# Table phase reworked: GpSimd centres whole chunks, the reciprocal deviation is applied when tables leave PSUM, and table stores move to the sync queue

A Trainium2 kernel in raw Bass, reviewed for correctness before it was run.

## The reference

~~~python
import numpy as np
import jax
import jax.numpy as jnp
def _softmax(x, axis=-1):
    return jax.nn.softmax(x, axis=axis)
def _gelu(x):
    return jax.nn.gelu(x, approximate=True)
def _silu(x):
    return jax.nn.silu(x)
def _sigmoid(x):
    return jax.nn.sigmoid(x)
def _layernorm(x, axis=-1, eps=1e-05):
    m = jnp.mean(x, axis=axis, keepdims=True)
    v = jnp.var(x, axis=axis, keepdims=True)
    return (x - m) / jnp.sqrt(v + eps)
def _scatter_add(tgt, idx, src, axis=0):
    return tgt.at[idx].add(src)
def _segment_sum(src, seg, n):
    return jax.ops.segment_sum(src, seg, n)
kernel_name = 'mk_gnn_preln_d1_gnn_r8_d2d58e'
def setup_inputs(seed: int=0):
    np.random.seed(seed)
    _w = jnp.asarray
    def _rec_inputs():
        import jax
        import jax.numpy as jnp
        _gk = jax.random.key(seed)
        x = -0.000202 + 1 * jax.random.normal(jax.random.fold_in(_gk, 1), (12500, 128), jnp.float32)
        src = jax.random.randint(jax.random.fold_in(_gk, 2), (200000,), 0, 12500, jnp.int32)
        dst = jax.random.randint(jax.random.fold_in(_gk, 3), (200000,), 0, 12500, jnp.int32)
        _o = jnp.argsort(dst, stable=True)
        src = src[_o]
        dst = dst[_o]
        edge_attr_128 = 0.000133148 + 1.00009 * jax.random.normal(jax.random.fold_in(_gk, 12), (200000, 128), jnp.float32)
        return (x, src, dst, edge_attr_128)
    x, src, dst, edge_attr_128 = _rec_inputs()
    def _L0_gnn_setup():
        import jax, jax.numpy as jnp
        import numpy as np
        N_NODES = 6250
        N_EDGES = 100000
        H = 128
        LN_EPS = 1e-05
        def _layernorm(h, gamma, beta):
            mu = jnp.mean(h, axis=-1, keepdims=True)
            var = jnp.mean(jnp.square(h - mu), axis=-1, keepdims=True)
            return gamma * (h - mu) * jax.lax.rsqrt(var + LN_EPS) + beta
        key = jax.random.key(seed)
        ks = jax.random.split(key, 8)
        x = jax.random.normal(ks[0], (N_NODES, H), dtype=jnp.float32)
        senders = jax.random.randint(ks[1], (N_EDGES,), 0, N_NODES, dtype=jnp.int32)
        receivers = jax.random.randint(ks[2], (N_EDGES,), 0, N_NODES, dtype=jnp.int32)
        edge_feat = jax.random.normal(ks[3], (N_EDGES, H), dtype=jnp.float32)
        lim = 1.0 / np.sqrt(3 * H)
        W1 = jax.random.uniform(ks[4], (3 * H, H), minval=-lim, maxval=lim, dtype=jnp.float32)
        b1 = jax.random.uniform(ks[5], (H,), minval=-lim, maxval=lim, dtype=jnp.float32)
        ln_gamma = jnp.ones((H,), dtype=jnp.float32)
        ln_beta = jnp.zeros((H,), dtype=jnp.float32)
        return {'x': x, 'senders': senders, 'receivers': receivers, 'edge_feat': edge_feat, 'W1': W1, 'b1': b1, 'ln_gamma': ln_gamma, 'ln_beta': ln_beta}
    _L0_gnn_all = _L0_gnn_setup()
    _L0_gnn_in = {k: v for k, v in _L0_gnn_all.items() if k in ('W1', 'b1', 'ln_gamma', 'ln_beta')}
    del _L0_gnn_all
    return {'x': x, 'src': src, 'dst': dst, 'edge_attr_128': edge_attr_128, 'L0_gnn_W1': _L0_gnn_in['W1'], 'L0_gnn_b1': _L0_gnn_in['b1'], 'L0_gnn_ln_gamma': _L0_gnn_in['ln_gamma'], 'L0_gnn_ln_beta': _L0_gnn_in['ln_beta']}
def reference(x, src, dst, edge_attr_128, L0_gnn_W1, L0_gnn_b1, L0_gnn_ln_gamma, L0_gnn_ln_beta):
    import jax
    import jax.numpy as jnp
    def _L0_gnn_ref(x, senders, receivers, edge_feat, W1, b1, ln_gamma, ln_beta):
        import jax, jax.numpy as jnp
        import numpy as np
        N_NODES = 6250
        N_EDGES = 100000
        H = 128
        LN_EPS = 1e-05
        def _layernorm(h, gamma, beta):
            mu = jnp.mean(h, axis=-1, keepdims=True)
            var = jnp.mean(jnp.square(h - mu), axis=-1, keepdims=True)
            return gamma * (h - mu) * jax.lax.rsqrt(var + LN_EPS) + beta
        cat = jnp.concatenate((x[senders], x[receivers], edge_feat), axis=-1)
        msg = jax.nn.relu(cat @ W1 + b1)
        aggr = jax.ops.segment_sum(msg, receivers, num_segments=x.shape[0])
        h = aggr + x
        return _layernorm(h, ln_gamma, ln_beta)
    h = jnp.maximum(_layernorm(x, axis=-1), 0.0)
    x = x + _L0_gnn_ref(h, src, dst, edge_attr_128, L0_gnn_W1, L0_gnn_b1, L0_gnn_ln_gamma, L0_gnn_ln_beta)
    return x
_drawn_inputs = setup_inputs
def setup_inputs(seed=0):
    import zlib
    import numpy as np
    out = dict(_drawn_inputs(seed))
    spreads = {'L0_gnn_ln_gamma': (1.0, 0.2), 'L0_gnn_ln_beta': (0.0, 0.1)}
    factors = {}
    for name, (base, spread) in spreads.items():
        noise = np.random.default_rng([zlib.crc32(name.encode()), seed]).standard_normal(out[name].shape)
        drawn = base * np.exp(spread * noise) if base else spread * noise
        out[name] = jnp.asarray(drawn.astype(out[name].dtype))
    for name, factor in factors.items():
        out[name] = (out[name] * factor).astype(out[name].dtype)
    return out
~~~

## The kernel before

This version passed the check below.

Parts that the change does not touch are left out, as marked.

~~~python
from contextlib import ExitStack
import concourse.bass as bass
from concourse import mybir
F32 = mybir.dt.float32
I32 = mybir.dt.int32
ALU = mybir.AluOpType
ACT = mybir.ActivationFunctionType
AX = mybir.AxisListType
P = 128
H = 128
EPS = 1e-5
SUB = 4
GROUP = P * SUB
UNROLL = 4
WIN = 64
LEAD = 128
AHEAD = 5
WIDE = 512
CHUNK = 7
DVE_BLOCKS = 3
def past(value, n):
    return not isinstance(value, int) or value >= n
def build(nc, x, src, dst, edge_attr, w1, b1, gamma, beta, out):
    N, E = x.shape[0], edge_attr.shape[0]
    BLOCKS = -(-N // P)
    LAST_ROWS = N - (BLOCKS - 1) * P
    FULL_GROUPS = E // GROUP
    GROUPS = -(-E // GROUP)
    ROUNDS = -(-GROUPS // UNROLL)
    TAIL_START = E - GROUP
    TAIL_DONE = (FULL_GROUPS * GROUP - TAIL_START) // SUB
    QUADS = 4
    ROWS = -(-GROUPS // QUADS)
    ID_ROWS = QUADS * ROWS
    PER_GROUP = P // UNROLL
    CHUNKS = BLOCKS // CHUNK
    ALL_BLOCKS = ROUNDS - 1 + AHEAD
    WIDES = -(-(BLOCKS * P) // WIDE)
    ID_LOADS = 2 + ROWS - (FULL_GROUPS - (QUADS - 1) * ROWS)
    LEFT = GROUPS - (ROUNDS - 1) * UNROLL
# ... lines 41 to 44 left out
    table_a = nc.dram_tensor("table_a", (BLOCKS * P, H), F32)
    table_b = nc.dram_tensor("table_b", (ALL_BLOCKS * P, H), F32)
    ctx = ExitStack()
    with ctx:
        def sb(name, shape, dt=F32):
            return ctx.enter_context(nc.sbuf_tensor(name, shape, dt))
        def bank(name):
            return ctx.enter_context(nc.psum_tensor(name, [P, 512], F32))
        def sem(name):
            return ctx.enter_context(nc.semaphore(name))
# ... lines 55 to 59 left out
        base_i = sb("base_i", [1, ID_ROWS], I32)
        scale_all = sb("scale_all", [P, ALL_BLOCKS])
        shift_all = sb("shift_all", [P, ALL_BLOCKS])
        ident = sb("ident", [P, P])
        ones = sb("ones", [P, P])
        zeros = sb("zeros", [P, P])
        eps = sb("eps", [P, 1])
        count = sb("count", [P, WIDE])
        w_a = sb("w_a", [P, H])
        w_b = sb("w_b", [P, H])
        w_c = sb("w_c", [P, H])
        b1_all = sb("b1_all", [P, H])
        gamma_all = sb("gamma_all", [P, H])
        beta_all = sb("beta_all", [P, H])
        flag = sb("flag", [1, 1], I32)
        normal = sb("normal", [P, 2, CHUNK, H])
        h_cols = sb("h_cols", [P, 2, CHUNK, P])
        a_out = sb("a_out", [P, 2, CHUNK, H])
        b_first = sb("b_first", [P, AHEAD, H])
        halves = sb("halves", [P, CHUNK, 6])
        pair_sum = sb("pair_sum", [P, CHUNK, 2])
        pair_gap = sb("pair_gap", [P, CHUNK])
        gap_sq = sb("gap_sq", [P, CHUNK])
        four_var = sb("four_var", [P, CHUNK])
        deviation = sb("deviation", [P, CHUNK])
        ids_at = ALL_BLOCKS * P - 4 * QUADS * GROUP
        ids_i = aggr[:, ids_at:ids_at + 2 * QUADS * GROUP].bitcast(I32).rearrange(
# ... lines 87 to 119 left out
        ps_turn = [[ps_edge[0], ps_edge[1]], [ps_hot[0], ps_hot[1]]]
        ps_tab = [[ps_pre[0], ps_pre[1]], [ps_sum, ps_fin]]
        ps_ids = [[ps_pre[0], ps_pre[1], ps_sum, ps_fin], [ps_edge[0], ps_edge[1], ps_hot[0], ps_hot[1]]]
        s_weights = sem("s_weights")
        s_ids = [sem("s_ids_src"), sem("s_ids_dst")]
        s_x = [sem("s_x0"), sem("s_x1")]
        s_pad = sem("s_pad")
        s_const = sem("s_const")
        s_cast = [sem("s_cast_src"), sem("s_cast_dst")]
        s_range = sem("s_range")
        s_diag = sem("s_diag")
        s_ids_turned = sem("s_ids_turned")
        s_ids_kept = sem("s_ids_kept")
        s_plan = sem("s_plan")
        s_plan_kept = sem("s_plan_kept")
        s_planned = sem("s_planned")
        s_vec = sem("s_vec")
        s_var = sem("s_var")
        s_dev = sem("s_dev")
        s_norm = sem("s_norm")
        s_normal_dve = sem("s_normal_dve")
        s_normal_pool = sem("s_normal_pool")
        s_turned = sem("s_turned")
        s_h_cols = sem("s_h_cols")
        s_tab = sem("s_tab")
        s_a_kept = sem("s_a_kept")
        s_a_stored = [sem("s_a_stored0"), sem("s_a_stored1")]
        s_b_first = sem("s_b_first")
        s_b_first_kept = sem("s_b_first_kept")
        s_b_stored = sem("s_b_stored")
        s_zero = sem("s_zero")
        s_gate_pool = sem("s_gate_pool")
        s_gate_dve = sem("s_gate_dve")
        s_edges = [sem(f"s_edges{u}") for u in range(UNROLL)]
        s_b_win = [sem(f"s_b_win{u}") for u in range(UNROLL)]
# ... lines 155 to 194 left out
        block = ctx.enter_context(nc.Block())
        def node_rows(tensor, c):
            return tensor[bass.ds(c * (CHUNK * P), CHUNK * P), :].rearrange("(b p) f -> p b f", p=P)
        def group_rows(start):
            return edge_attr[bass.ds(start, GROUP), :].rearrange("(p k) f -> p (k f)", p=P)
        def start_of(i, u):
            if isinstance(i, int) and i * UNROLL + u >= FULL_GROUPS:
                return TAIL_START
            return i * (UNROLL * GROUP) + u * GROUP
        def x_block(b):
            return x_all[:, bass.ds(b, 1), :].rearrange("p o f -> p (o f)")
        def before(i, u):
# ... lines 207 to 210 left out
        def _(sp):
            def load_x(c, par):
                if not isinstance(c, int) or c < CHUNKS - 1:
                    sp.dma_start(x_all[:, bass.ds(c * CHUNK, CHUNK), :], node_rows(x, c)).then_inc(s_x[par], 16)
                else:
                    first = (CHUNKS - 1) * CHUNK
                    sp.dma_start(x_all[:, first:BLOCKS - 1, :],
                                 x[first * P:(BLOCKS - 1) * P, :].rearrange("(b p) f -> p b f", p=P)
                                 ).then_inc(s_x[par], 16)
                    sp.wait_ge(s_pad, 1)
                    sp.dma_start(x_all[0:LAST_ROWS, BLOCKS - 1, :], x[(BLOCKS - 1) * P:N, :]
                                 ).then_inc(s_x[par], 16)
            def load_ids(a, ids):
                full = FULL_GROUPS - (QUADS - 1) * ROWS
# ... lines 225 to 230 left out
                for r in range(full, ROWS):
                    sp.dma_start(ids_i[r:r + 1, a, QUADS - 1, :],
                                 ids[TAIL_START:E].rearrange("(r e) -> r e", r=1)).then_inc(s_ids[a], 16)
            load_x(0, 0)
            load_ids(1, dst)
            load_x(1, 1)
            load_ids(0, src)
            sp.dma_start(w_a[:, :], w1[0:H, :]).then_inc(s_weights, 16)
            sp.dma_start(w_b[:, :], w1[H:2 * H, :]).then_inc(s_weights, 16)
            sp.dma_start(w_c[:, :], w1[2 * H:3 * H, :]).then_inc(s_weights, 16)
            for tile, row in ((b1_all, b1), (gamma_all, gamma), (beta_all, beta)):
                sp.dma_start(tile[:, :], row.rearrange("(o f) -> o f", o=1).to_broadcast([P, H])
                             ).then_inc(s_weights, 16)
            with sp.Fori(1, CHUNKS // 2 - 1) as pair:
                for par in range(2):
                    sp.wait_ge(s_x[par], pair * 16)
                    load_x(pair * 2 + par, par)
            for par in range(2):
                sp.wait_ge(s_x[par], (CHUNKS // 2 - 1) * 16)
                load_x(CHUNKS - 2 + par, par)
            sp.wait_ge(s_planned, 3)
            crooked = sp.value_load(flag[0:1, 0:1], min_val=0, max_val=ID_ROWS)
            with sp.If(crooked < 1):
                def step(i, u):
                    g = i * UNROLL + u
                    if past(i, 1):
                        sp.wait_ge(s_edge_turned, g - UNROLL + 1)
                    sp.dma_start(edges[:, u, :], group_rows(start_of(i, u))).then_inc(s_edges[u], 16)
                    if past(i, 1):
                        sp.wait_ge(s_pre, g - UNROLL + 1)
                    if u == 0:
                        sp.wait_ge(s_b_stored, 16 if isinstance(i, int) and i < 2 else (i - 1) * 16)
                    base = sp.value_load(base_i[0:1, bass.ds(g, 1)], min_val=0, max_val=N - 1)
                    sp.dma_start(b_win[0:WIN, u, :], table_b[bass.ds(base, WIN), :]).then_inc(s_b_win[u], 16)
                sp.wait_ge(s_zero, 1)
                for i in range(3):
                    for u in range(UNROLL):
                        step(i, u)
                with sp.Fori(3, ROUNDS - 1) as i:
                    for u in range(UNROLL):
                        step(i, u)
                    sp.wait_ge(s_out, i - 2)
                    sp.dma_start(out[bass.ds((i - 3) * P, P), :], out_rows[:, :]).then_inc(s_out_stored, 16)
                for u in range(LEFT):
                    step(ROUNDS - 1, u)
# ... lines 276 to 281 left out
            with sp.Else():
                def load(g, start):
                    sp.wait_ge(g_turned, g)
                    sp.dma_start(edges[:, 0, :], group_rows(start)).then_inc(g_edges, 16)
                with sp.Fori(0, FULL_GROUPS) as g:
                    load(g, g * GROUP)
                load(FULL_GROUPS, TAIL_START)
                with sp.Fori(0, BLOCKS - 1) as b:
                    sp.wait_ge(s_out, b + 1)
                    sp.dma_start(out[bass.ds(b * P, P), :], out_rows[:, :]).then_inc(s_out_stored, 16)
                sp.wait_ge(s_out, BLOCKS)
                sp.dma_start(out[(BLOCKS - 1) * P:N, :], out_rows[0:LAST_ROWS, :]).then_inc(s_out_stored, 16)
                sp.wait_ge(s_out_stored, BLOCKS * 16)
        def normalise(eng, c, par, k):
            b = c * CHUNK + k
            return eng.tensor_scalar(normal[:, par, k, :], x_block(b), scale_all[:, bass.ds(b, 1)],
                                     shift_all[:, bass.ds(b, 1)], ALU.mult, ALU.add)
        @block.gpsimd
        def _(pool):
            pool.memset(ident[:, :], 0.0).then_inc(s_const, 1)
            pool.memset(ones[:, :], 1.0).then_inc(s_const, 1)
            pool.iota(even[:, :], pattern=[[ROWS * PER_GROUP, QUADS]], base=0, channel_multiplier=PER_GROUP,
                      allow_small_or_imprecise_dtypes=True).then_inc(s_const, 1)
            pool.memset(eps[:, :], EPS).then_inc(s_const, 1)
            pool.wait_ge(s_const, 4)
            pool.affine_select(out=ident[:, :], in_=ident[:, :], compare_op=ALU.not_equal, fill=1.0,
                               base=0, pattern=[[-1, P]], channel_multiplier=1).then_inc(s_const, 1)
            pool.memset(x_all[:, BLOCKS - 1:ALL_BLOCKS, :], 0.0).then_inc(s_pad, 1)
            pool.iota(count[:, :], pattern=[[1, WIDE]], base=0, channel_multiplier=0,
                      allow_small_or_imprecise_dtypes=True)
            pool.memset(scale_all[:, BLOCKS:ALL_BLOCKS], 0.0)
            pool.memset(shift_all[:, BLOCKS:ALL_BLOCKS], 0.0)
            pool.memset(zeros[:, :], 0.0)
            pool.memset(b_win[:, :, :], 0.0)
            pool.memset(onehot[:, :, :, :], 0.0).then_inc(s_zero, 1)
            def chunk(c, par):
                pool.wait_ge(s_norm, c + 1)
                if past(c, 2):
                    pool.wait_ge(s_turned, c - 1)
                for k in range(DVE_BLOCKS, CHUNK):
                    ins = normalise(pool, c, par, k)
                ins.then_inc(s_normal_pool, 1)
            chunk(0, 0)
            chunk(1, 1)
            with pool.Fori(1, CHUNKS // 2) as pair:
                for par in range(2):
                    chunk(pair * 2 + par, par)
            pool.wait_ge(s_planned, 3)
            crooked = pool.value_load(flag[0:1, 0:1], min_val=0, max_val=ID_ROWS)
            for par in range(2):
                pool.wait_ge(s_a_stored[par], (CHUNKS // 2) * 16)
            with pool.If(crooked < 1):
                def step(i, u):
# ... lines 335 to 338 left out
                    for k in range(SUB):
                        pool.indirect_dma_start(
                            a_rows[:, u, k, :], None, table_a[:, :],
                            bass.IndirectOffsetOnAxis(ap=picks[:, u, k:k + 1], axis=0),
                        ).then_inc(s_a_rows[u][k], 16)
# ... lines 344 to 350 left out
            with pool.Else():
                pool.wait_ge(s_b_stored, (BLOCKS - AHEAD + 1) * 16)
                with pool.Fori(0, GROUPS) as g:
                    pool.wait_ge(g_picks, (g + 1) * 2)
# ... lines 355 to 366 left out
        def _(pe):
            pe.wait_ge(s_const, 5)
            def turn_ids(a):
                pe.wait_ge(s_cast[a], 1)
                for q in range(QUADS):
                    for k in range(SUB):
                        mm = pe.transpose(ps_ids[a][q][:, k * ROWS:(k + 1) * ROWS],
                                          ids_f[0:ROWS, a, q, k::SUB], ident[0:ROWS, 0:ROWS])
                    mm.then_inc(s_ids_turned, 1)
            turn_ids(1)
# ... lines 377 to 379 left out
            for q in range(QUADS):
                pe.matmul(ps_sum[:, q * ROWS:(q + 1) * ROWS], ones[0:ROWS, :], diagonal[0:ROWS, q, 0:ROWS],
                          start=True, stop=True)
            for q in range(QUADS):
                mm = pe.matmul(ps_fin[0:1, 0:1], bad[0:ROWS, q:q + 1], ones[0:ROWS, 0:1],
                               start=(q == 0), stop=(q == QUADS - 1))
            mm.then_inc(s_plan, 1)
            pe.wait_ge(s_weights, 96)
            def turn_chunk(c, par):
                pe.wait_ge(s_normal_dve, c + 1)
                pe.wait_ge(s_normal_pool, c + 1)
                if past(c, 2):
                    pe.wait_ge(s_h_cols, c - 1)
                for k in range(CHUNK):
                    mm = pe.transpose(ps_turn[par][k // 4][:, (k % 4) * P:(k % 4 + 1) * P],
                                      normal[:, par, k, :], ident[:, :])
                mm.then_inc(s_turned, 1)
            def table_chunk(c, par):
                pe.wait_ge(s_h_cols, c + 1)
                if past(c, 2):
                    pe.wait_ge(s_a_kept, c - 1)
                for k in range(CHUNK):
                    mm = pe.matmul(ps_tab[par][k // 4][:, (k % 4) * H:(k % 4 + 1) * H],
                                   h_cols[:, par, k, :], w_a[:, :], start=True, stop=True)
                mm.then_inc(s_tab, 1)
            turn_chunk(0, 0)
            turn_chunk(1, 1)
            table_chunk(0, 0)
            pe.wait_ge(s_plan_kept, 1)
            for k in range(AHEAD):
                mm = pe.matmul(ps_tab[1][k // 4][:, (k % 4) * H:(k % 4 + 1) * H],
                               h_cols[:, 0, k, :], w_b[:, :], start=True, stop=True)
            mm.then_inc(s_b_first, 1)
            pe.wait_ge(s_b_first_kept, 1)
            with pe.Fori(1, CHUNKS // 2) as pair:
                for par in range(2):
                    turn_chunk(pair * 2 + par, par)
                    table_chunk(pair * 2 + par - 1, 1 - par)
            table_chunk(CHUNKS - 1, 1)
            pe.wait_ge(s_planned, 3)
            crooked = pe.value_load(flag[0:1, 0:1], min_val=0, max_val=ID_ROWS)
            pe.wait_ge(s_h_cols, CHUNKS)
            pe.wait_ge(s_a_kept, CHUNKS)
            def turn_total(b):
                pe.wait_ge(s_staged, b + 1)
                if past(b, 1):
                    pe.wait_ge(s_total, b)
                pe.transpose(ps_total, staged[:, :], ident[:, :]).then_inc(s_fin_turned, 1)
            def turn_hb(j):
                pe.wait_ge(s_hb, j + 1)
                if past(j, 1):
                    pe.wait_ge(s_b_kept, j)
                pe.transpose(ps_hb, hb_rows[:, :], ident[:, :]).then_inc(s_hb_turned, 1)
            def table_b_block(j):
                pe.wait_ge(s_hb_cols, j + 1)
# ... lines 435 to 502 left out
            with pe.Else():
# ... lines 504 to 507 left out
                with pe.Fori(0, GROUPS) as g:
# ... lines 509 to 518 left out
                    mm.then_inc(g_pre, 1)
                    with pe.Fori(0, WIDES) as w:
                        pe.wait_ge(g_msg, g + 1)
                        pe.wait_ge(g_hot, g * WIDES + w + 1)
# ... lines 523 to 526 left out
                        mm.then_inc(g_sum, 1)
                with pe.Fori(0, BLOCKS) as b:
                    turn_total(b)
        @block.scalar
        def _(act):
            act.wait_ge(s_const, 5)
            def deviate_chunk(c):
                act.wait_ge(s_var, c + 1)
                if past(c, 1):
                    act.wait_ge(s_norm, c)
                act.activation(deviation[:, :], four_var[:, :], ACT.Sqrt, bias=eps[:, 0:1], scale=0.25
                               ).then_inc(s_dev, 1)
            def h_columns(c, par):
                act.wait_ge(s_turned, c + 1)
                if past(c, 2):
                    act.wait_ge(s_tab, c - 1)
                act.activation(h_cols[:, par, 0:4, :].rearrange("p b n -> p (b n)"), ps_turn[par][0][:, :], ACT.Relu)
                act.activation(h_cols[:, par, 4:CHUNK, :].rearrange("p b n -> p (b n)"),
                               ps_turn[par][1][:, 0:(CHUNK - 4) * P], ACT.Relu).then_inc(s_h_cols, 1)
            def keep_a(c, par, half):
                act.wait_ge(s_tab, c + 1)
                if past(half, 1):
                    act.wait_ge(s_a_stored[par], half * 16)
                for m in range(2):
                    nb = min(4, CHUNK - 4 * m)
                    ins = act.activation(a_out[:, par, 4 * m:4 * m + nb, :].rearrange("p b f -> p (b f)"),
                                         ps_tab[par][m][:, 0:nb * H], ACT.Copy)
                ins.then_inc(s_a_kept, 1)
                act.wait_ge(s_a_kept, c + 1)
                act.dma_start(node_rows(table_a, c), a_out[:, par, :, :]).then_inc(s_a_stored[par], 16)
            deviate_chunk(0)
            for a, ids, at in ((1, dst_f, 0), (0, src_f, QUADS)):
                if a == 0:
                    act.wait_ge(s_ids[0], ID_LOADS * 16)
                    act.activation(ids_f[0:ROWS, 0, :, :], ids_i[0:ROWS, 0, :, :], ACT.Copy).then_inc(s_cast[0], 1)
                for q in range(QUADS):
                    act.wait_ge(s_ids_turned, at + q + 1)
                    act.activation(ids[:, q * ROWS:(q + 1) * ROWS, :].rearrange("p r k -> p k r"),
                                   ps_ids[a][q][:, 0:SUB * ROWS].rearrange("p (k r) -> p k r", k=SUB),
                                   ACT.Copy).then_inc(s_ids_kept, 1)
            deviate_chunk(1)
            h_columns(0, 0)
            deviate_chunk(2)
            h_columns(1, 1)
            keep_a(0, 0, 0)
            act.wait_ge(s_b_first_kept, 1)
            act.dma_start(table_b[0:AHEAD * P, :].rearrange("(b p) f -> p b f", p=P), b_first[:, :, :]
                          ).then_inc(s_b_stored, 16)
            with act.Fori(1, CHUNKS // 2 - 1) as pair:
                for par in range(2):
                    c = pair * 2 + par
                    deviate_chunk(c + 1)
                    h_columns(c, par)
                    keep_a(c - 1, 1 - par, pair - 1 + par)
            c = CHUNKS - 2
            deviate_chunk(c + 1)
            h_columns(c, 0)
            keep_a(c - 1, 1, CHUNKS // 2 - 2)
            h_columns(c + 1, 1)
            keep_a(c, 0, CHUNKS // 2 - 1)
            keep_a(c + 1, 1, CHUNKS // 2 - 1)
            act.wait_ge(s_planned, 3)
            crooked = act.value_load(flag[0:1, 0:1], min_val=0, max_val=ID_ROWS)
# ... lines 590 to 592 left out
            def stage(b):
                if past(b, 1):
                    act.wait_ge(s_fin_turned, b)
                    act.wait_ge(s_total, b)
                act.activation(staged[:, :], aggr[:, bass.ds(b * P, P)], ACT.Copy).then_inc(s_staged, 1)
                h_of(h_again[:, :], b).then_inc(s_h_again, 1)
            def deviate(b):
# ... lines 600 to 603 left out
            def h_ahead(j):
                if past(j, 1):
                    act.wait_ge(s_hb_turned, j)
                h_of(hb_rows[:, :], j + AHEAD).then_inc(s_hb, 1)
            def store_b(j):
                act.wait_ge(s_b_kept, j + 1)
                act.dma_start(table_b[bass.ds((j + AHEAD) * P, P), :], b_rows[:, :]).then_inc(s_b_stored, 16)
            with act.If(crooked < 1):
                def columns(i, u):
                    g = i * UNROLL + u
                    act.wait_ge(s_edge_turned, g + 1)
                    if past(g, 2):
                        act.wait_ge(s_pre, g - 1)
                    act.activation(edge_cols[:, u % 2, :], ps_edge[u % 2][:, :], ACT.Copy).then_inc(s_edge_cols, 1)
                    act.wait_ge(s_hot_turned, g + 1)
                    act.activation(onehot_cols[:, u % 2, :], ps_hot[u % 2][:, :], ACT.Copy).then_inc(s_hot_cols, 1)
                def relu(i, u):
                    act.wait_ge(s_z, i * UNROLL + u + 1)
# ... lines 622 to 649 left out
            with act.Else():
                with act.Fori(0, BLOCKS - AHEAD) as j:
                    h_ahead(j)
                    store_b(j)
                with act.Fori(0, GROUPS) as g:
                    act.wait_ge(g_turned, g + 1)
                    act.activation(edge_cols[:, 0, :], ps_edge[0][:, :], ACT.Copy).then_inc(g_cols, 1)
                    act.wait_ge(g_z2, g + 1)
                    act.activation(msg[:, 0, :, :], msg[:, 0, :, :], ACT.Relu).then_inc(g_msg, 1)
                act.wait_ge(g_added, GROUPS * WIDES)
                with act.Fori(0, BLOCKS) as b:
                    stage(b)
                    deviate(b)
        @block.vector
        def _(dve):
            def statistics(c, par, half):
                loads = 1 if not isinstance(c, int) or c < CHUNKS - 1 else 2
                dve.wait_ge(s_x[par], (half + loads) * 16)
                for k in range(CHUNK):
                    ins = dve.bn_stats(halves[:, k, :], x_block(c * CHUNK + k))
                ins.then_inc(s_vec, 1)
                dve.wait_ge(s_vec, c * 4 + 1)
                if past(c, 1):
                    dve.wait_ge(s_norm, c)
                dve.tensor_tensor(pair_gap[:, :], halves[:, :, 1], halves[:, :, 4], ALU.subtract).then_inc(s_vec, 1)
                dve.tensor_tensor(pair_sum[:, :, :], halves[:, :, 1:3], halves[:, :, 4:6], ALU.add)
                dve.wait_ge(s_vec, c * 4 + 2)
                dve.tensor_tensor(gap_sq[:, :], pair_gap[:, :], pair_gap[:, :], ALU.mult).then_inc(s_vec, 1)
                dve.wait_ge(s_vec, c * 4 + 3)
                if past(c, 1):
                    dve.wait_ge(s_dev, c)
                dve.scalar_tensor_tensor(out=four_var[:, :], in0=pair_sum[:, :, 1], scalar=4.0 / H,
                                         in1=gap_sq[:, :], op0=ALU.mult, op1=ALU.add).then_inc(s_var, 1)
            def scale_and_shift(c):
                at = bass.ds(c * CHUNK, CHUNK)
                dve.wait_ge(s_dev, c + 1)
                dve.reciprocal(scale_all[:, at], deviation[:, :]).then_inc(s_vec, 1)
                dve.wait_ge(s_vec, c * 4 + 4)
                dve.scalar_tensor_tensor(out=shift_all[:, at], in0=pair_sum[:, :, 0], scalar=-0.5,
                                         in1=scale_all[:, at], op0=ALU.mult, op1=ALU.mult).then_inc(s_norm, 1)
            def chunk(c, par):
                dve.wait_ge(s_norm, c + 1)
                if past(c, 2):
                    dve.wait_ge(s_turned, c - 1)
                for k in range(DVE_BLOCKS):
                    ins = normalise(dve, c, par, k)
                ins.then_inc(s_normal_dve, 1)
            statistics(0, 0, 0)
            dve.wait_ge(s_ids[1], ID_LOADS * 16)
            dve.tensor_copy(ids_f[0:ROWS, 1, :, :], ids_i[0:ROWS, 1, :, :]).then_inc(s_cast[1], 1)
            scale_and_shift(0)
            chunk(0, 0)
            dve.wait_ge(s_cast[1], 1)
            dve.tensor_reduce(lowest[0:ROWS, :], ids_f[0:ROWS, 1, :, :], AX.X, ALU.min).then_inc(s_range, 1)
            dve.tensor_reduce(highest[0:ROWS, :], ids_f[0:ROWS, 1, :, :], AX.X, ALU.max).then_inc(s_range, 1)
            statistics(1, 1, 0)
            dve.wait_ge(s_range, 2)
            dve.wait_ge(s_const, 5)
            for q in range(QUADS):
                ins = dve.tensor_scalar(diagonal[0:ROWS, q, 0:ROWS], ident[0:ROWS, 0:ROWS], lowest[0:ROWS, q:q + 1],
                                        None, ALU.mult)
            ins.then_inc(s_diag, 1)
            dve.tensor_tensor(highest[0:ROWS, :], highest[0:ROWS, :], lowest[0:ROWS, :], ALU.subtract
                              ).then_inc(s_range, 1)
            dve.tensor_tensor(even[0:ROWS, :], lowest[0:ROWS, :], even[0:ROWS, :], ALU.subtract
                              ).then_inc(s_range, 1)
            dve.wait_ge(s_range, 4)
            dve.tensor_scalar(highest[0:ROWS, :], highest[0:ROWS, :], float(WIN), None, ALU.is_ge
                              ).then_inc(s_range, 1)
            dve.tensor_tensor(even[0:ROWS, :], even[0:ROWS, :], even[0:ROWS, :], ALU.mult).then_inc(s_range, 1)
            dve.wait_ge(s_range, 6)
            dve.scalar_tensor_tensor(out=bad[0:ROWS, :], in0=even[0:ROWS, :], scalar=float(LEAD * LEAD),
                                     in1=highest[0:ROWS, :], op0=ALU.is_gt, op1=ALU.max).then_inc(s_diag, 1)
            scale_and_shift(1)
            chunk(1, 1)
            statistics(2, 0, 1)
            scale_and_shift(2)
            dve.wait_ge(s_plan, 1)
            dve.tensor_copy(base_i[:, :], ps_sum[0:1, 0:ID_ROWS]).then_inc(s_planned, 1)
            dve.tensor_copy(flag[:, :], ps_fin[0:1, 0:1]).then_inc(s_planned, 1)
            dve.tensor_copy(base_all[:, :], ps_sum[:, 0:ID_ROWS]).then_inc(s_plan_kept, 1)
            dve.wait_ge(s_ids_kept, QUADS)
            dve.memset(dst_f[0:TAIL_DONE, FULL_GROUPS, :], -1.0).then_inc(s_planned, 1)
            dve.wait_ge(s_b_first, 1)
            dve.wait_ge(s_weights, 96)
            for m, nb in enumerate((4, AHEAD - 4)):
                ins = dve.tensor_tensor(b_first[:, 4 * m:4 * m + nb, :],
                                        ps_tab[1][m][:, 0:nb * H].rearrange("p (b f) -> p b f", b=nb),
                                        b1_all[:, :].unsqueeze(1).to_broadcast([P, nb, H]), ALU.add)
            ins.then_inc(s_b_first_kept, 1)
            with dve.Fori(1, CHUNKS // 2 - 1) as pair:
                chunk(pair * 2, 0)
                statistics(pair * 2 + 1, 1, pair)
                scale_and_shift(pair * 2 + 1)
                chunk(pair * 2 + 1, 1)
                statistics(pair * 2 + 2, 0, pair + 1)
                scale_and_shift(pair * 2 + 2)
            chunk(CHUNKS - 2, 0)
            statistics(CHUNKS - 1, 1, CHUNKS // 2 - 1)
            scale_and_shift(CHUNKS - 1)
            chunk(CHUNKS - 1, 1)
            dve.wait_ge(s_planned, 3)
            crooked = dve.value_load(flag[0:1, 0:1], min_val=0, max_val=ID_ROWS)
            dve.wait_ge(s_zero, 1)
            dve.wait_ge(s_ids_kept, 2 * QUADS)
            def hb_columns(j):
                dve.wait_ge(s_hb_turned, j + 1)
                if past(j, 1):
                    dve.wait_ge(s_b_tab, j)
                dve.tensor_copy(hb_cols[:, :], ps_hb).then_inc(s_hb_cols, 1)
            def keep_b(j):
                dve.wait_ge(s_b_tab, j + 1)
                dve.wait_ge(s_b_stored, (j + 1) * 16)
                dve.tensor_tensor(b_rows[:, :], ps_b, b1_all[:, :], ALU.add).then_inc(s_b_kept, 1)
            def add_h(b):
                dve.wait_ge(s_fin_turned, b + 1)
                dve.wait_ge(s_h_again, b + 1)
                if past(b, 1):
                    dve.wait_ge(s_o_vec, b * 5)
                dve.tensor_tensor(total[:, :], ps_total, h_again[:, :], ALU.add).then_inc(s_total, 1)
                dve.wait_ge(s_total, b + 1)
                dve.bn_stats(o_halves[:, :], total[:, :]).then_inc(s_o_vec, 1)
# ... lines 772 to 774 left out
            def finish(b):
                dve.wait_ge(s_o_dev, b + 1)
                dve.reciprocal(o_scale[:, :], o_dev[:, :]).then_inc(s_o_vec, 1)
                if past(b, 1):
                    dve.wait_ge(s_out_stored, b * 16)
                dve.wait_ge(s_o_vec, b * 5 + 2)
                dve.tensor_scalar(out_rows[:, :], total[:, :], o_moments[:, 0:1], o_scale[:, 0:1],
                                  ALU.subtract, ALU.mult).then_inc(s_o_vec, 1)
                dve.wait_ge(s_o_vec, b * 5 + 3)
                dve.tensor_tensor(out_rows[:, :], out_rows[:, :], gamma_all[:, :], ALU.mult).then_inc(s_o_vec, 1)
                dve.wait_ge(s_o_vec, b * 5 + 4)
                dve.tensor_tensor(out_rows[:, :], out_rows[:, :], beta_all[:, :], ALU.add).then_inc(s_o_vec, 1)
                dve.wait_ge(s_o_vec, b * 5 + 5)
                dve.tensor_tensor(out_rows[:, :], out_rows[:, :], x_block(b), ALU.add).then_inc(s_out, 1)
            with dve.If(crooked < 1):
                def pick(i, u):
# ... lines 791 to 801 left out
                def add_a(i, u):
# ... lines 803 to 808 left out
                    dve.tensor_tensor(msg[:, u % 2, :, :].rearrange("p k f -> p (k f)"), ps_pre[u % 2][:, :],
                                      a_rows[:, u, :, :].rearrange("p k f -> p (k f)"), ALU.add).then_inc(s_z, 1)
                def add_sums(i, u):
                    g = i * UNROLL + u
# ... lines 813 to 816 left out
                    at = aggr[:, bass.ds(base, WIN)]
                    dve.tensor_tensor(at, ps_sums[u % 2], at, ALU.add).then_inc(s_added, 1)
                def clear(j):
                    dve.tensor_copy(aggr[:, bass.ds((j + AHEAD) * P, P)], zeros[:, :])
# ... lines 821 to 842 left out
                dve.tensor_tensor(dst_f[:, :, :], dst_f[:, :, :],
                                  base_all[:, :].unsqueeze(2).to_broadcast([P, ID_ROWS, SUB]),
                                  ALU.subtract).then_inc(s_rel, 1)
                dve.memset(aggr[:, 0:AHEAD * P], 0.0)
                dve.wait_ge(s_rel, 1)
# ... lines 848 to 859 left out
            with dve.Else():
# ... lines 861 to 864 left out
                with dve.Fori(0, GROUPS) as g:
# ... lines 866 to 869 left out
                    dve.tensor_copy(picks[:, 0, :], senders).then_inc(g_picks, 1)
                    dve.tensor_scalar(picks[:, 1, :], receivers, 0.0, None, ALU.max).then_inc(g_picks, 1)
                    dve.wait_ge(g_pre, g + 1)
                    for k in range(2 * SUB):
# ... lines 874 to 876 left out
                    dve.tensor_tensor(z, ps_pre[0][:, :], a_rows[:, 0, :, :].rearrange("p k f -> p (k f)"),
                                      ALU.add).then_inc(g_z, 1)
                    dve.wait_ge(g_z, g + 1)
                    dve.tensor_tensor(z, z, a_rows[:, 1, :, :].rearrange("p k f -> p (k f)"), ALU.add
                                      ).then_inc(g_z2, 1)
                    with dve.Fori(0, WIDES) as w:
                        dve.wait_ge(g_added, g * WIDES + w)
                        dve.wait_ge(g_rel, g * WIDES + w)
                        for k in range(SUB):
                            ins = dve.tensor_scalar(onehot[:, k, :, :].rearrange("p k n -> p (k n)"), count[:, :],
                                                    receivers[:, k:k + 1], None, ALU.is_equal)
                        ins.then_inc(g_hot, 1)
                        dve.wait_ge(g_hot, g * WIDES + w + 1)
                        dve.tensor_scalar(receivers, receivers, -float(WIDE), None, ALU.add).then_inc(g_rel, 1)
                        dve.wait_ge(g_sum, g * WIDES + w + 1)
                        at = aggr[:, bass.ds(w * WIDE, WIDE)]
                        dve.tensor_tensor(at, ps_sum[:, :], at, ALU.add).then_inc(g_added, 1)
                with dve.Fori(0, BLOCKS) as b:
                    add_h(b)
                    finish(b)
_INS = ["x", "src", "dst", "edge_attr_128", "L0_gnn_W1", "L0_gnn_b1", "L0_gnn_ln_gamma", "L0_gnn_ln_beta"]
def kernel(**inputs):
# ... lines 899 to 904 left out
    for name in _INS:
        a = _np.ascontiguousarray(inputs[name])
        arrays[f"in_{name}"] = a
        args.append(nc.dram_tensor(f"in_{name}", a.shape, _mybir.dt.from_np(a.dtype), kind="ExternalInput").ap())
    shape = inputs["x"].shape
    args.append(nc.dram_tensor("out_0", shape, _mybir.dt.float32, kind="ExternalOutput").ap())
# ... lines 911 to 914 left out
~~~

## The change

The layer norm's positive scale commutes with relu and with the matmul, so the table phase can transpose `x - mean` and multiply by `scale_all` when the product leaves PSUM. GpSimd does the centring in one broadcast subtract per chunk, which frees VectorE from normalising blocks and takes the reciprocal off the path to the transposes. VectorE and ScalarE share the scaled evacuation, one PSUM bank each. The stores of `table_a` go to the SP queue, interleaved with the x loads, which run `X_LEAD` pairs ahead.

~~~diff
--- before.py
+++ after.py
@@ -13,12 +13,12 @@
 GROUP = P * SUB
 UNROLL = 4
 WIN = 64
 LEAD = 128
+X_LEAD = 3
 AHEAD = 5
 WIDE = 512
 CHUNK = 7
-DVE_BLOCKS = 3
 def past(value, n):
     return not isinstance(value, int) or value >= n
 def build(nc, x, src, dst, edge_attr, w1, b1, gamma, beta, out):
     N, E = x.shape[0], edge_attr.shape[0]
@@ -71,9 +71,10 @@
         b1_all = sb("b1_all", [P, H])
         gamma_all = sb("gamma_all", [P, H])
         beta_all = sb("beta_all", [P, H])
         flag = sb("flag", [1, 1], I32)
-        normal = sb("normal", [P, 2, CHUNK, H])
+        centred = sb("centred", [P, 2, CHUNK, H])
+        mean = sb("mean", [P, CHUNK])
         h_cols = sb("h_cols", [P, 2, CHUNK, P])
         a_out = sb("a_out", [P, 2, CHUNK, H])
         b_first = sb("b_first", [P, AHEAD, H])
         halves = sb("halves", [P, CHUNK, 6])
@@ -135,15 +136,16 @@
         s_planned = sem("s_planned")
         s_vec = sem("s_vec")
         s_var = sem("s_var")
         s_dev = sem("s_dev")
+        s_mean = sem("s_mean")
+        s_scale = sem("s_scale")
         s_norm = sem("s_norm")
-        s_normal_dve = sem("s_normal_dve")
-        s_normal_pool = sem("s_normal_pool")
+        s_centred = sem("s_centred")
         s_turned = sem("s_turned")
         s_h_cols = sem("s_h_cols")
         s_tab = sem("s_tab")
-        s_a_kept = sem("s_a_kept")
+        s_a_kept = [sem("s_a_kept_dve"), sem("s_a_kept_act")]
         s_a_stored = [sem("s_a_stored0"), sem("s_a_stored1")]
         s_b_first = sem("s_b_first")
         s_b_first_kept = sem("s_b_first_kept")
         s_b_stored = sem("s_b_stored")
@@ -240,15 +242,28 @@
             sp.dma_start(w_c[:, :], w1[2 * H:3 * H, :]).then_inc(s_weights, 16)
             for tile, row in ((b1_all, b1), (gamma_all, gamma), (beta_all, beta)):
                 sp.dma_start(tile[:, :], row.rearrange("(o f) -> o f", o=1).to_broadcast([P, H])
                              ).then_inc(s_weights, 16)
-            with sp.Fori(1, CHUNKS // 2 - 1) as pair:
+            def next_x(pair, par):
+                sp.wait_ge(s_x[par], pair * 16)
+                load_x(pair * 2 + par, par)
+            def store_a(pair, par):
+                for kept in s_a_kept:
+                    sp.wait_ge(kept, pair * 2 + par + 1)
+                sp.dma_start(node_rows(table_a, pair * 2 + par), a_out[:, par, :, :]).then_inc(s_a_stored[par], 16)
+            for pair in range(1, X_LEAD):
                 for par in range(2):
-                    sp.wait_ge(s_x[par], pair * 16)
-                    load_x(pair * 2 + par, par)
+                    next_x(pair, par)
+            with sp.Fori(0, CHUNKS // 2 - 1 - X_LEAD) as pair:
+                for par in range(2):
+                    store_a(pair, par)
+                    next_x(pair + X_LEAD, par)
             for par in range(2):
-                sp.wait_ge(s_x[par], (CHUNKS // 2 - 1) * 16)
-                load_x(CHUNKS - 2 + par, par)
+                store_a(CHUNKS // 2 - 1 - X_LEAD, par)
+                next_x(CHUNKS // 2 - 1, par)
+            with sp.Fori(CHUNKS // 2 - X_LEAD, CHUNKS // 2) as pair:
+                for par in range(2):
+                    store_a(pair, par)
             sp.wait_ge(s_planned, 3)
             crooked = sp.value_load(flag[0:1, 0:1], min_val=0, max_val=ID_ROWS)
             with sp.If(crooked < 1):
                 def step(i, u):
@@ -291,12 +306,8 @@
                     sp.dma_start(out[bass.ds(b * P, P), :], out_rows[:, :]).then_inc(s_out_stored, 16)
                 sp.wait_ge(s_out, BLOCKS)
                 sp.dma_start(out[(BLOCKS - 1) * P:N, :], out_rows[0:LAST_ROWS, :]).then_inc(s_out_stored, 16)
                 sp.wait_ge(s_out_stored, BLOCKS * 16)
-        def normalise(eng, c, par, k):
-            b = c * CHUNK + k
-            return eng.tensor_scalar(normal[:, par, k, :], x_block(b), scale_all[:, bass.ds(b, 1)],
-                                     shift_all[:, bass.ds(b, 1)], ALU.mult, ALU.add)
         @block.gpsimd
         def _(pool):
             pool.memset(ident[:, :], 0.0).then_inc(s_const, 1)
             pool.memset(ones[:, :], 1.0).then_inc(s_const, 1)
@@ -314,14 +325,14 @@
             pool.memset(zeros[:, :], 0.0)
             pool.memset(b_win[:, :, :], 0.0)
             pool.memset(onehot[:, :, :, :], 0.0).then_inc(s_zero, 1)
             def chunk(c, par):
-                pool.wait_ge(s_norm, c + 1)
+                pool.wait_ge(s_mean, c + 1)
                 if past(c, 2):
                     pool.wait_ge(s_turned, c - 1)
-                for k in range(DVE_BLOCKS, CHUNK):
-                    ins = normalise(pool, c, par, k)
-                ins.then_inc(s_normal_pool, 1)
+                pool.tensor_tensor(centred[:, par, :, :], x_all[:, bass.ds(c * CHUNK, CHUNK), :],
+                                   mean[:, :].unsqueeze(2).to_broadcast([P, CHUNK, H]), ALU.subtract
+                                   ).then_inc(s_centred, 1)
             chunk(0, 0)
             chunk(1, 1)
             with pool.Fori(1, CHUNKS // 2) as pair:
                 for par in range(2):
@@ -385,20 +396,20 @@
                                start=(q == 0), stop=(q == QUADS - 1))
             mm.then_inc(s_plan, 1)
             pe.wait_ge(s_weights, 96)
             def turn_chunk(c, par):
-                pe.wait_ge(s_normal_dve, c + 1)
-                pe.wait_ge(s_normal_pool, c + 1)
+                pe.wait_ge(s_centred, c + 1)
                 if past(c, 2):
                     pe.wait_ge(s_h_cols, c - 1)
                 for k in range(CHUNK):
                     mm = pe.transpose(ps_turn[par][k // 4][:, (k % 4) * P:(k % 4 + 1) * P],
-                                      normal[:, par, k, :], ident[:, :])
+                                      centred[:, par, k, :], ident[:, :])
                 mm.then_inc(s_turned, 1)
             def table_chunk(c, par):
                 pe.wait_ge(s_h_cols, c + 1)
                 if past(c, 2):
-                    pe.wait_ge(s_a_kept, c - 1)
+                    for kept in s_a_kept:
+                        pe.wait_ge(kept, c - 1)
                 for k in range(CHUNK):
                     mm = pe.matmul(ps_tab[par][k // 4][:, (k % 4) * H:(k % 4 + 1) * H],
                                    h_cols[:, par, k, :], w_a[:, :], start=True, stop=True)
                 mm.then_inc(s_tab, 1)
@@ -418,9 +429,10 @@
             table_chunk(CHUNKS - 1, 1)
             pe.wait_ge(s_planned, 3)
             crooked = pe.value_load(flag[0:1, 0:1], min_val=0, max_val=ID_ROWS)
             pe.wait_ge(s_h_cols, CHUNKS)
-            pe.wait_ge(s_a_kept, CHUNKS)
+            for kept in s_a_kept:
+                pe.wait_ge(kept, CHUNKS)
             def turn_total(b):
                 pe.wait_ge(s_staged, b + 1)
                 if past(b, 1):
                     pe.wait_ge(s_total, b)
@@ -532,9 +544,9 @@
             act.wait_ge(s_const, 5)
             def deviate_chunk(c):
                 act.wait_ge(s_var, c + 1)
                 if past(c, 1):
-                    act.wait_ge(s_norm, c)
+                    act.wait_ge(s_scale, c)
                 act.activation(deviation[:, :], four_var[:, :], ACT.Sqrt, bias=eps[:, 0:1], scale=0.25
                                ).then_inc(s_dev, 1)
             def h_columns(c, par):
                 act.wait_ge(s_turned, c + 1)
@@ -546,15 +558,13 @@
             def keep_a(c, par, half):
                 act.wait_ge(s_tab, c + 1)
                 if past(half, 1):
                     act.wait_ge(s_a_stored[par], half * 16)
-                for m in range(2):
-                    nb = min(4, CHUNK - 4 * m)
-                    ins = act.activation(a_out[:, par, 4 * m:4 * m + nb, :].rearrange("p b f -> p (b f)"),
-                                         ps_tab[par][m][:, 0:nb * H], ACT.Copy)
-                ins.then_inc(s_a_kept, 1)
-                act.wait_ge(s_a_kept, c + 1)
-                act.dma_start(node_rows(table_a, c), a_out[:, par, :, :]).then_inc(s_a_stored[par], 16)
+                act.wait_ge(s_scale, c + 1)
+                for k in range(4, CHUNK):
+                    ins = act.activation(a_out[:, par, k, :], ps_tab[par][1][:, (k - 4) * H:(k - 3) * H],
+                                         ACT.Copy, scale=scale_all[:, bass.ds(c * CHUNK + k, 1)])
+                ins.then_inc(s_a_kept[1], 1)
             deviate_chunk(0)
             for a, ids, at in ((1, dst_f, 0), (0, src_f, QUADS)):
                 if a == 0:
                     act.wait_ge(s_ids[0], ID_LOADS * 16)
@@ -568,9 +578,9 @@
             h_columns(0, 0)
             deviate_chunk(2)
             h_columns(1, 1)
             keep_a(0, 0, 0)
-            act.wait_ge(s_b_first_kept, 1)
+            act.wait_ge(s_b_first_kept, 2)
             act.dma_start(table_b[0:AHEAD * P, :].rearrange("(b p) f -> p b f", p=P), b_first[:, :, :]
                           ).then_inc(s_b_stored, 16)
             with act.Fori(1, CHUNKS // 2 - 1) as pair:
                 for par in range(2):
@@ -667,39 +677,39 @@
                 dve.wait_ge(s_x[par], (half + loads) * 16)
                 for k in range(CHUNK):
                     ins = dve.bn_stats(halves[:, k, :], x_block(c * CHUNK + k))
                 ins.then_inc(s_vec, 1)
-                dve.wait_ge(s_vec, c * 4 + 1)
+                dve.wait_ge(s_vec, c * 3 + 1)
                 if past(c, 1):
-                    dve.wait_ge(s_norm, c)
-                dve.tensor_tensor(pair_gap[:, :], halves[:, :, 1], halves[:, :, 4], ALU.subtract).then_inc(s_vec, 1)
-                dve.tensor_tensor(pair_sum[:, :, :], halves[:, :, 1:3], halves[:, :, 4:6], ALU.add)
-                dve.wait_ge(s_vec, c * 4 + 2)
+                    dve.wait_ge(s_centred, c)
+                dve.tensor_tensor(pair_gap[:, :], halves[:, :, 1], halves[:, :, 4], ALU.subtract)
+                dve.tensor_tensor(pair_sum[:, :, :], halves[:, :, 1:3], halves[:, :, 4:6], ALU.add).then_inc(s_vec, 1)
+                dve.wait_ge(s_vec, c * 3 + 2)
+                dve.tensor_scalar(mean[:, :], pair_sum[:, :, 0], 0.5, None, ALU.mult).then_inc(s_mean, 1)
                 dve.tensor_tensor(gap_sq[:, :], pair_gap[:, :], pair_gap[:, :], ALU.mult).then_inc(s_vec, 1)
-                dve.wait_ge(s_vec, c * 4 + 3)
+                dve.wait_ge(s_vec, c * 3 + 3)
                 if past(c, 1):
                     dve.wait_ge(s_dev, c)
                 dve.scalar_tensor_tensor(out=four_var[:, :], in0=pair_sum[:, :, 1], scalar=4.0 / H,
                                          in1=gap_sq[:, :], op0=ALU.mult, op1=ALU.add).then_inc(s_var, 1)
             def scale_and_shift(c):
                 at = bass.ds(c * CHUNK, CHUNK)
                 dve.wait_ge(s_dev, c + 1)
-                dve.reciprocal(scale_all[:, at], deviation[:, :]).then_inc(s_vec, 1)
-                dve.wait_ge(s_vec, c * 4 + 4)
-                dve.scalar_tensor_tensor(out=shift_all[:, at], in0=pair_sum[:, :, 0], scalar=-0.5,
+                dve.reciprocal(scale_all[:, at], deviation[:, :]).then_inc(s_scale, 1)
+                dve.wait_ge(s_scale, c + 1)
+                dve.scalar_tensor_tensor(out=shift_all[:, at], in0=mean[:, :], scalar=-1.0,
                                          in1=scale_all[:, at], op0=ALU.mult, op1=ALU.mult).then_inc(s_norm, 1)
-            def chunk(c, par):
-                dve.wait_ge(s_norm, c + 1)
-                if past(c, 2):
-                    dve.wait_ge(s_turned, c - 1)
-                for k in range(DVE_BLOCKS):
-                    ins = normalise(dve, c, par, k)
-                ins.then_inc(s_normal_dve, 1)
+            def keep_a(c, par, half):
+                dve.wait_ge(s_tab, c + 1)
+                if past(half, 1):
+                    dve.wait_ge(s_a_stored[par], half * 16)
+                dve.tensor_tensor(a_out[:, par, 0:4, :], ps_tab[par][0][:, :].rearrange("p (b f) -> p b f", b=4),
+                                  scale_all[:, bass.ds(c * CHUNK, 4)].unsqueeze(2).to_broadcast([P, 4, H]), ALU.mult
+                                  ).then_inc(s_a_kept[0], 1)
             statistics(0, 0, 0)
             dve.wait_ge(s_ids[1], ID_LOADS * 16)
             dve.tensor_copy(ids_f[0:ROWS, 1, :, :], ids_i[0:ROWS, 1, :, :]).then_inc(s_cast[1], 1)
             scale_and_shift(0)
-            chunk(0, 0)
             dve.wait_ge(s_cast[1], 1)
             dve.tensor_reduce(lowest[0:ROWS, :], ids_f[0:ROWS, 1, :, :], AX.X, ALU.min).then_inc(s_range, 1)
             dve.tensor_reduce(highest[0:ROWS, :], ids_f[0:ROWS, 1, :, :], AX.X, ALU.max).then_inc(s_range, 1)
             statistics(1, 1, 0)
@@ -720,11 +730,11 @@
             dve.wait_ge(s_range, 6)
             dve.scalar_tensor_tensor(out=bad[0:ROWS, :], in0=even[0:ROWS, :], scalar=float(LEAD * LEAD),
                                      in1=highest[0:ROWS, :], op0=ALU.is_gt, op1=ALU.max).then_inc(s_diag, 1)
             scale_and_shift(1)
-            chunk(1, 1)
             statistics(2, 0, 1)
             scale_and_shift(2)
+            keep_a(0, 0, 0)
             dve.wait_ge(s_plan, 1)
             dve.tensor_copy(base_i[:, :], ps_sum[0:1, 0:ID_ROWS]).then_inc(s_planned, 1)
             dve.tensor_copy(flag[:, :], ps_fin[0:1, 0:1]).then_inc(s_planned, 1)
             dve.tensor_copy(base_all[:, :], ps_sum[:, 0:ID_ROWS]).then_inc(s_plan_kept, 1)
@@ -734,21 +744,23 @@
             dve.wait_ge(s_weights, 96)
             for m, nb in enumerate((4, AHEAD - 4)):
                 ins = dve.tensor_tensor(b_first[:, 4 * m:4 * m + nb, :],
                                         ps_tab[1][m][:, 0:nb * H].rearrange("p (b f) -> p b f", b=nb),
-                                        b1_all[:, :].unsqueeze(1).to_broadcast([P, nb, H]), ALU.add)
+                                        scale_all[:, 4 * m:4 * m + nb].unsqueeze(2).to_broadcast([P, nb, H]), ALU.mult)
             ins.then_inc(s_b_first_kept, 1)
+            dve.wait_ge(s_b_first_kept, 1)
+            dve.tensor_tensor(b_first[:, :, :], b_first[:, :, :],
+                              b1_all[:, :].unsqueeze(1).to_broadcast([P, AHEAD, H]), ALU.add).then_inc(s_b_first_kept, 1)
             with dve.Fori(1, CHUNKS // 2 - 1) as pair:
-                chunk(pair * 2, 0)
-                statistics(pair * 2 + 1, 1, pair)
-                scale_and_shift(pair * 2 + 1)
-                chunk(pair * 2 + 1, 1)
-                statistics(pair * 2 + 2, 0, pair + 1)
-                scale_and_shift(pair * 2 + 2)
-            chunk(CHUNKS - 2, 0)
+                for par in range(2):
+                    c = pair * 2 + par
+                    statistics(c + 1, 1 - par, pair + par)
+                    scale_and_shift(c + 1)
+                    keep_a(c - 1, 1 - par, pair - 1 + par)
             statistics(CHUNKS - 1, 1, CHUNKS // 2 - 1)
             scale_and_shift(CHUNKS - 1)
-            chunk(CHUNKS - 1, 1)
+            for c in range(CHUNKS - 3, CHUNKS):
+                keep_a(c, c % 2, c // 2)
             dve.wait_ge(s_planned, 3)
             crooked = dve.value_load(flag[0:1, 0:1], min_val=0, max_val=ID_ROWS)
             dve.wait_ge(s_zero, 1)
             dve.wait_ge(s_ids_kept, 2 * QUADS)
~~~

## The check

The check is the build for the chip, then a run in the instruction-level simulator with its race detector on. The run must end, and the outputs must be finite and agree with the reference within bounds. The ways it can end:

A. it passes
B. a data race: two accesses to the same memory (SBUF, PSUM or DRAM) that nothing orders, a PSUM bank conflict among them
C. a semaphore race: a wait that different increments can meet, or an increment or clear that is not ordered with a wait and can change what the wait sees
D. deadlock or hang: instructions wait on each other for ever, whether the build finds the cycle, the simulator stops, or the run times out
E. NaN or inf turns up in an output or on the way
F. wrong values: finite, but they differ from the reference by more than the check allows
G. a read of memory that was never written or still holds another tile's data, or an access out of bounds
H. the build refuses the kernel: no space, an operand or instruction that the hardware rules do not allow, or a check of the builder such as low-precision accumulation
I. the chip stops the program with an error

## The review, before the run

The sizes are BLOCKS = 98, CHUNKS = 14, CHUNKS // 2 = 7 and X_LEAD = 3.

**SP order, the place of least trust.** Loads now queue behind stores, so a cycle is possible.
- Chunks 0–5 are loaded before any store. `Fori(0, 3)` stores 0–5 and loads 6–11. The middle part stores 6, 7 and loads 12, 13. `Fori(4, 7)` stores 8–13. Each chunk is stored once and loaded once.
- The store of chunk c needs VectorE's `keep_a(c)`, which follows `statistics(c + 2)`. Loads through c + 5 are already issued by then, so no cycle forms.
- `next_x` waits `pair * 16`, so one load per parity is in flight. Chunk 13 has two DMAs and its wait is (6 + 2) * 16 = 128, which matches.

**Start-up.** VectorE's `keep_a(0, 0, 0)` stands before `wait_ge(s_plan, 1)`. It needs `s_tab` 1. PE's `table_chunk(0, 0)` precedes `pe.wait_ge(s_plan_kept, 1)` and needs `s_centred` 2, `s_h_cols` 1 and the weights. All of these are reachable.

**Steady state.** At step c:
- `statistics(c+1)` needs `s_centred` c+1.
- GpSimd `chunk(c)` needs `s_mean` c+1 and `s_turned` c-1.
- `turn_chunk(c)` needs `s_h_cols` c-1.
- `table_chunk(c-1)` needs `s_h_cols` c and both `s_a_kept` at c-2.

Each is produced in an earlier step or earlier in the same one. The tail (VectorE keeping 11, 12, 13 after `scale_and_shift(13)`) also resolves.

**Counts.** `s_vec` now gets three increments per chunk (last `bn_stats`, `pair_sum`, `gap_sq`), and the waits are c*3+1, +2, +3. `s_b_first_kept` reaches 2: PE needs only the PSUM read (1), and ScalarE's DMA waits for 2. `s_a_stored` reaches 7 * 16 per parity, as GpSimd expects.

**`mean`, single buffer.**
- GpSimd's read of chunk c-1 is closed by `dve.wait_ge(s_centred, c)`.
- VectorE's own read in the `shift_all` instruction precedes the next chunk's `bn_stats`, whose increment is awaited before `mean` is rewritten.
- `pair_gap` has no increment of its own. `pair_sum` follows it on the same engine and is awaited, the pattern the earlier version used.

**`deviation`.** ScalarE rewrites it after `s_scale` c, which the reciprocal that reads it raises.

**`shift_all`.** Nobody waits on `s_norm` now, yet ScalarE's later `h_of` presumably reads the shift. `deviate_chunk(13)` waits for `s_var` 14, which covers chunks 0–12. For chunk 13, ScalarE's `keep_a(13, 1, 6)` waits for the store of chunk 11. That store waits for VectorE's `keep_a(11)`, issued after `scale_and_shift(13)`. It is ordered.

**`a_out`.** VectorE writes blocks 0–3 and ScalarE 4–6. Both wait `half * 16` on `s_a_stored[par]`, and SP waits for both `s_a_kept`. Only one store per parity is in flight, so no partial DMA count can satisfy a wait.

**`centred` and `h_cols`.** `s_turned` c-1 and `s_tab` c-1 guard reuse. The extra read of `h_cols[:, 0]` for `b_first` is covered by ScalarE's wait on `s_b_first_kept`.

**PSUM.** VectorE reads `ps_tab[par][0]` and ScalarE `ps_tab[par][1]`, which are different banks. PE rewrites after both kept semaphores, and waits for both at 14 before the main phase. GpSimd touches only SBUF, and VectorE has one PSUM input per instruction.

**Numerics.** The scale is positive, so `relu(x-mean) @ W * scale` equals the old value. Scale is per node, and nodes are the partitions of `ps_tab`. `b1` is added after the scaling. Padding rows are zero and give a finite scale of about 316.

**Reads and space.** `x_all`'s padded block is zeroed before its partial load, and `s_mean` orders GpSimd behind both. `mean` costs 28 bytes per partition.

**Builder rules.** `ACT.Copy` with a per-partition `scale=` is a new operand form. The Trainium skill's "ScalarE activation tables" page says scale may be a per-partition SBUF pointer whichever table is read. The lines left out could hide a stale name, though nothing suggests it.

Chances: A 83, B 5, C 2, D 3, E 1, F 2, G 1, H 3, I 0.

Forecast: A

## The result

The version passed the check.

## An earlier try

An earlier version of this change failed with a data race:

~~~text
RaceCondition: Single-core race (core 0)
READ(pair_gap) without proper synchronization with prior op WRITE(pair_gap) which is DVE instruction #9, but this READ is only synchronized with DVE instructions through #8.
Prior Instruction I-2336 : DVE TensorTensor out=[dt.float32@pair_gap_set:[[7, 128], [1, 7]]] in=[dt.float32@halves_set+1:[[42, 128], [6, 7]], dt.float32@halves_set+4:[[42, 128], [6, 7]]] op=AluOpType.subtract 
Current Instruction I-2339 : DVE TensorTensor out=[dt.float32@gap_sq_set:[[7, 128], [1, 7]]] in=[dt.float32@pair_gap_set:[[7, 128], [1, 7]], dt.float32@pair_gap_set:[[7, 128], [1, 7]]] op=AluOpType.mult  update:S[s_vec]++1
~~~

From that version to this one:

~~~diff
--- before.py
+++ after.py
@@ -675,20 +675,20 @@
             def statistics(c, par, half):
                 loads = 1 if not isinstance(c, int) or c < CHUNKS - 1 else 2
                 dve.wait_ge(s_x[par], (half + loads) * 16)
                 for k in range(CHUNK):
                     ins = dve.bn_stats(halves[:, k, :], x_block(c * CHUNK + k))
                 ins.then_inc(s_vec, 1)
                 dve.wait_ge(s_vec, c * 3 + 1)
                 if past(c, 1):
                     dve.wait_ge(s_centred, c)
+                dve.tensor_tensor(pair_gap[:, :], halves[:, :, 1], halves[:, :, 4], ALU.subtract)
                 dve.tensor_tensor(pair_sum[:, :, :], halves[:, :, 1:3], halves[:, :, 4:6], ALU.add).then_inc(s_vec, 1)
-                dve.tensor_tensor(pair_gap[:, :], halves[:, :, 1], halves[:, :, 4], ALU.subtract)
                 dve.wait_ge(s_vec, c * 3 + 2)
                 dve.tensor_scalar(mean[:, :], pair_sum[:, :, 0], 0.5, None, ALU.mult).then_inc(s_mean, 1)
                 dve.tensor_tensor(gap_sq[:, :], pair_gap[:, :], pair_gap[:, :], ALU.mult).then_inc(s_vec, 1)
                 dve.wait_ge(s_vec, c * 3 + 3)
                 if past(c, 1):
                     dve.wait_ge(s_dev, c)
                 dve.scalar_tensor_tensor(out=four_var[:, :], in0=pair_sum[:, :, 1], scalar=4.0 / H,
                                          in1=gap_sq[:, :], op0=ALU.mult, op1=ALU.add).then_inc(s_var, 1)
             def scale_and_shift(c):
~~~

## Why

**`pair_gap`, the place that decided an earlier try.** VectorE now issues `pair_gap`, which carries no increment, and then `pair_sum`, which ends in `.then_inc(s_vec, 1)`. The next wait is `dve.wait_ge(s_vec, c * 3 + 2)`, and `gap_sq` reads `pair_gap` behind it. The increment sits on the later of the two instructions, so meeting the wait also covers the earlier one.

The earlier try had the same instructions and the same counts, with these two lines swapped. On the first call, `statistics(0, 0, 0)`, the seven `bn_stats` are VectorE instructions 1 to 7. `pair_sum` is 8 and `pair_gap` is 9, which agrees with the tool: the write is "DVE instruction #9" and the read is "only synchronized with DVE instructions through #8". With the swap undone, the increment is on number 9 and the run passes.

**The other VectorE scratch.** `s_vec` gets three increments per chunk: the last `bn_stats`, `pair_sum` and `gap_sq`. The waits are `c * 3 + 1`, `+ 2` and `+ 3`. The reciprocal now counts on `s_scale`. Leaving the old factor of 4 would ask chunk 1 for a count of 5 where only 4 had been posted, and VectorE would stand there for ever (not run).

**`mean`, one buffer between two engines.** GpSimd reads it behind `pool.wait_ge(s_mean, c + 1)`. VectorE rewrites it only after `dve.wait_ge(s_centred, c)`. Without that second wait nothing shown would hold the new mean back from GpSimd's read of the old one (not run).

**Loads behind stores on SP.** VectorE's `keep_a(c)` stands after `statistics(c + 2)`, so the store of chunk c needs the load of chunk c + 2. With `X_LEAD = 3`, chunks 0 to 5 are loaded before the first store, and the lead holds until all 14 are loaded.

With `X_LEAD = 1` (not run), SP would stand at `store_a(0, 0)`, with the load of chunk 2 next in its order. VectorE would stand at `statistics(2, 0, 1)`, with `keep_a(0, 0, 0)` behind it. SP would wait for VectorE's `s_a_kept`, and VectorE for SP's load. By the same count, a lead of 2 would be enough to keep this cycle from forming (not run).

**`shift_all` without a waiter in the lines shown.** The last write, for chunk 13, precedes VectorE's `keep_a(11)` in the tail. ScalarE's `keep_a(13, 1, 6)` waits for 96 on `s_a_stored[1]`, which includes the store of chunk 11. SP issues that store only after both `s_a_kept` reach 12. So the write is ordered before ScalarE's later work. `s_scale` alone would not show this, since the reciprocal raises it before the shift is written.

**`b_first`.** PE needs only its PSUM banks back and waits for 1 on `s_b_first_kept`. ScalarE's DMA waits for 2, after `b1` is added. Left at 1, the store could read rows that the add was still writing (not run). The same wait stands between PE's use of `h_cols[:, 0]` for `b_first` and its overwriting in `h_columns(2, 0)`. That call's own wait for `s_turned` 3 orders the two as well, since PE turns chunk 2 after the `b_first` matmuls.

**PSUM and numbers.** In `keep_a`, VectorE reads `ps_tab[par][0]`, ScalarE `ps_tab[par][1]`, and PE waits for both counts before the next chunk of that parity reuses them. The reciprocal deviation is positive and belongs to one node. It therefore passes through relu and the matmul and can be applied per partition afterwards, with `b1` added last.

**Not settled.** The tool's report names one race, so the earlier try says nothing about the other places. For those the pass and the reading of the code stand together, without a run that leaves a wait out. Nothing shown says which side of `crooked < 1` the run took.

## On a chip

The pass leaves open whether one increment on `pair_sum` also makes the preceding `pair_gap` write visible on silicon. The Trainium skill's page "VectorE: DVE Perf Modes" reports stale same-engine reads on trn2 with no semaphore between consecutive ops, and that a semaphore or one intervening op removed them. This code has intervening ops and a semaphore wait, though the increment is on `pair_sum` and not on the writer of `pair_gap`, and no chip run of it is shown.

## The review in hindsight

The forecast was right. The step that mattered is the remark that "`pair_gap` has no increment of its own. `pair_sum` follows it on the same engine and is awaited". The earlier try confirms that the order of those two lines is what keeps the read safe.

The support it added, "the pattern the earlier version used", holds in principle but passes over a difference. In the kernel before the change `pair_gap` carried the increment and `pair_sum` did not. `pair_sum` was covered by the later increment on `gap_sq`. The principle is the same, but the roles had been exchanged, and that exchange is where the order could go wrong.

The review gave its least trust to SP's order, which its counts closed correctly: loads run to chunk c + 5 before a store that needs c + 2. The chain it found for `shift_all` also holds in the lines shown.

## What to carry to other kernels

When one increment is meant to cover several compute instructions of one engine, check that it sits on the last of them or on a later one; it does not cover what follows it. Do not carry this over to DMAs, where a later one's full count says nothing about an earlier one's data on SDMA engines that post no +1 for the later one, or to an increment on a sequencer instruction such as a nop, which can fire while earlier engine work is still in flight. When an increment moves from one instruction to its neighbour, go through every reader of both results again, even if the counts and the waits still agree. Swapping two independent-looking lines around an increment was enough to make a race here.
